# A change to a kernel

A Trainium2 kernel in raw Bass. Each change is traced through the code before it is run; then its result is given, and at the end why.

## The inputs

The reference program's inputs, by name, type and shape:

~~~text
x: float32 [4096, 256]
adj: float32 [4096, 4096]
L0_gnn_W: float32 [256, 256]
L0_gnn_b: float32 [256]
L1_gnn_W: float32 [256, 256]
~~~

## The kernel

This version passes the check below. Parts that the changes do not touch are left out, as marked.

~~~python
from contextlib import ExitStack
import concourse.bass as bass
from concourse import mybir
P = 128
N = 4096
F = 256
T = N // P
C = 4
Q = T // C
W = C * P
CHUNKS = Q * Q
TAIL = Q - 2
K = T // 2
RAW = 3
BYTES = 9
RING = 3
HIDS = 8
BANKS = 8
KT = F // P
G = F + 4
FW = 2 * F + 4
F32 = mybir.dt.float32
# ... lines 23 to 25 left out
ALU = mybir.AluOpType
ACT = mybir.ActivationFunctionType
AXIS = mybir.AxisListType
LN_EPS = 1e-5
EPS = 1e-10
ATANH_MAX = 0.99999988079071044921875
ATANH_TOP = 8.317766166719343
SERIES_BELOW = 0.25
SERIES = [2.0 / (2 * n + 1) for n in range(6)]
HALF_SERIES = [1.0 / (2 * n + 1) for n in range(6)]
GAP_MIN = 2.0 ** -23
SUM_MAX = 2.5
LENGTHS = [(0, 28), (28, 32)]
WEIGHTS = [(0, 8), (8, 16), (16, 24), (24, 28), (28, 32)]
SECOND = [(0, 8), (8, 16), (16, 20), (20, 24), (24, 26), (26, 28), (28, 30), (30, 32)]
def adj_resnorm(nc, x, x_cols, adj_cols, adj_tail, w0, bias, w1, out):
    x_rows = x.rearrange("(q p c) f -> p q (c f)", p=P, c=C)
    out_rows = out.rearrange("(q p c) f -> q p (c f)", p=P, c=C)
    with ExitStack() as ctx:
        def sb(name, shape, dt=F32):
            return ctx.enter_context(nc.sbuf_tensor(name, shape, dt))
        def sem(name):
            return ctx.enter_context(nc.semaphore(name))
        feats = sb("feats", [P, T, FW], F32R)
        nodes = sb("nodes", [P, T, F])
        wide = sb("wide", [P, T * G])
# ... lines 52 to 54 left out
        w0_sb = sb("w0_sb", [P, KT, F])
        w1_sb = sb("w1_sb", [P, KT, F])
        bias_sb = sb("bias_sb", [P, F])
        ident = sb("ident", [P, P])
        x1T_sb = sb("x1T_sb", [P, 2 * F])
        junk = sb("junk", [P, F])
        deg_parts = sb("deg_parts", [P, T, Q])
        stats = sb("stats", [P, T, 6])
        moments = sb("moments", [P, T, 2])
# ... lines 64 to 68 left out
        triple_roots = sb("triple_roots", [P, 3, T])
        below = sb("below", [P, T], U32)
        one = {n: sb(n, [P, T]) for n in (
            "deg", "inv_deg", "ratio", "mx_ss", "nom_ss", "pos_ss", "neg_ss", "x_norm", "v1", "v2", "v3", "arg", "fun",
            "mx_square", "mx_norm", "scale", "gamma1", "den", "den_size", "inv_size", "alpha_size", "positive",
            "sign", "reduced", "gap", "both", "pull", "pulled", "reach", "factor", "variance", "rstd", "warm")}
        xT = wide[:, 0:T * F].rearrange("p (q k i) -> p q k i", q=Q, k=KT)
        x_again = wide[:, 0:T * F].rearrange("p (t f) -> p t f", t=T)
        mx = x_again
        sums = wide[:, :].rearrange("p (t g) -> p t g", t=T)
        hid = nodes[:, T - HIDS:T, :]
        banks = ctx.enter_context(nc.psum_tensor("banks", [P, BANKS, 512], F32))
        acc = banks[:, 0:C, :]
        p_rows = banks[:, C:C + 2, :]
        p_dense = banks[:, C + 2:C + 4, :]
        x1T = [x1T_sb[:, :], w0_sb[:, :, :].rearrange("p k n -> p (k n)")]
        w0_landed = sem("w0_landed")
        first_landed = sem("first_landed")
        bias_landed = sem("bias_landed")
        w1_landed = sem("w1_landed")
        xT_landed = [sem(f"xT_landed{q}") for q in range(Q)]
        x_landed = [sem(f"x_landed{g}") for g in range(4)]
        raw_landed = [sem(f"raw_landed{i}") for i in range(RAW)]
        const_ready = sem("const_ready")
        dense_done = sem("dense_done")
        hid_ready = sem("hid_ready")
        hi_done = sem("hi_done")
        split_done = sem("split_done")
        marked = sem("marked")
        ring_ready = sem("ring_ready")
        chunk_done = sem("chunk_done")
# ... lines 100 to 110 left out
        sums_stored = sem("sums_stored")
# ... lines 112 to 115 left out
        step = sem("step")
# ... lines 117 to 121 left out
        def parts_of(g):
            first, end = SECOND[g]
            if g < len(SECOND) - 1:
                return [slice(first, end)]
            return [slice(first, end - 1), slice(end - 1, end)]
        def end_of_tile(t):
            b, c = divmod(t, C)
            return Q * b + 2 * c + 1 if b >= TAIL else Q * b + Q - 1
        block = ctx.enter_context(nc.Block())
        @block.sync
        def _(sp):
            def load_xT(q):
                sp.dma_start(xT[:, q, :, :], x_cols[q]).then_inc(xT_landed[q], 16)
            def load_chunk(n):
                if RAW <= n < CHUNKS + RAW:
                    sp.wait_ge(marked, n - RAW + 1)
                if n >= CHUNKS + RAW:
                    sp.wait_ge(ring_ready, n - RAW + 1)
                source = adj_cols[(n % CHUNKS) // Q, n % Q]
                if n >= CHUNKS + TAIL * Q:
                    source = adj_tail[n // Q - Q - TAIL, n % Q]
                sp.dma_start(raw[:, n % RAW, :, :], source).then_inc(raw_landed[n % RAW], 16)
            sp.dma_start(xT[:, 0, :, 0:P], x_cols[0, :, :, 0:P]).then_inc(first_landed, 16)
            sp.dma_start(xT[:, 0, :, P:W], x_cols[0, :, :, P:W]).then_inc(xT_landed[0], 16)
            load_xT(1)
            load_chunk(0)
            load_xT(2)
            load_chunk(1)
            load_xT(3)
            load_chunk(2)
            for q in range(4, Q):
                load_xT(q)
            for n in range(RAW, CHUNKS):
                load_chunk(n)
                if n >= 24 and n % 6 == 0 and n < 48:
                    g = (n - 24) // 6
                    if g == 0:
                        sp.wait_ge(dense_done, T)
                    sp.dma_start(x_again[:, 8 * g:8 * (g + 1), :].rearrange("p (q c) f -> p q (c f)", c=C),
                                 x_rows[:, 2 * g:2 * (g + 1), :]).then_inc(x_landed[g], 16)
                if n == 50:
                    sp.dma_start(w1_sb[:, :, :], w1.rearrange("(k p) n -> p k n", p=P)).then_inc(w1_landed, 16)
            for n in range(CHUNKS, 2 * CHUNKS):
                load_chunk(n)
            for q in range(Q - 1):
                sp.wait_ge(rows_out, C * (q + 1))
                sp.dma_start(out_rows[q], nodes[:, C * q:C * (q + 1), :].rearrange("p c f -> p (c f)"))\
                    .then_inc(out_stored, 16)
            for part in parts_of(len(SECOND) - 2) + parts_of(len(SECOND) - 1):
                sp.wait_ge(rows_out, part.stop)
                sp.dma_start(out_rows[Q - 1, :, (part.start % C) * F:((part.stop - 1) % C + 1) * F],
                             nodes[:, part, :].rearrange("p c f -> p (c f)")).then_inc(out_stored, 16)
            sp.wait_ge(out_stored, 16 * (Q - 1 + 3))
        @block.gpsimd
        def _(pool):
            pool.memset(ident[:, :], 0.0).then_inc(const_ready, 1)
            pool.wait_ge(const_ready, 1)
            pool.affine_select(out=ident[:, :], in_=ident[:, :], compare_op=ALU.not_equal, fill=1.0, base=0,
                               pattern=[[-1, P]], channel_multiplier=1).then_inc(const_ready, 1)
            pool.memset(exponents[:, 0, :], -0.5)
            pool.memset(exponents[:, 1, :], 0.5)
            pool.memset(halves[:, :, :], 0.5)
            pool.memset(one["warm"][:, :], 0.5)
            pool.memset(feats[:, :, 2 * F + 1:2 * F + 2].bitcast(F32), 1.0)
            pool.memset(feats[:, :, 2 * F + 3:FW].bitcast(F32), 0.0).then_inc(const_ready, 1)
            for t in range(T):
                pool.wait_ge(hi_done, t + 1)
                pool.tensor_tensor(feats[:, t, F:2 * F], hid[:, t % HIDS, :], feats[:, t, 0:F].bitcast(F32),
                                   ALU.subtract).then_inc(split_done, 1)
            class Asked:
                made = 0
            def power(dst, src, exponent):
                Asked.made += 1
                pool.wait_ge(pow_arg, Asked.made)
                pool.tensor_tensor(dst, src, exponent, ALU.pow).then_inc(pow_done, 1)
            def spread_roots(q):
                at = slice(C * q, C * (q + 1))
                power(roots[:, :, at], spread[:, :, at], exponents[:, :, at])
            def length(g):
                at = slice(*WEIGHTS[g])
                power(one["mx_norm"][:, at], one["mx_square"][:, at], halves[:, 0, at])
            def high_features(q, weights):
                pool.wait_ge(scale_ready, weights)
                pool.wait_ge(chunk_done, CHUNKS - Q + q + 1)
                for t in range(C * q, C * (q + 1)):
                    pool.tensor_scalar(feats[:, t, 0:F], mx[:, t, :], one["scale"][:, t:t + 1], None, ALU.mult)\
                        .then_inc(hi1_done, 1)
            pool.wait_ge(const_ready, 3)
            for q in range(Q - 1):
                spread_roots(q)
            length(0)
            length(1)
            high_features(0, 1)
            high_features(1, 1)
            high_features(2, 2)
            length(2)
            high_features(3, 2)
            high_features(4, 3)
            spread_roots(Q - 1)
            length(3)
            high_features(5, 3)
            high_features(6, 4)
            length(4)
            high_features(7, 5)
            for g in range(len(SECOND)):
                at = slice(*SECOND[g])
                power(triple_roots[:, 0:2, at], triple[:, 0:2, at], halves[:, 0:2, at])
                power(triple_roots[:, 2, at], triple[:, 2, at], halves[:, 2, at])
                for part in parts_of(g):
                    power(one["rstd"][:, part], one["variance"][:, part], exponents[:, 0, part])
        @block.scalar
        def _(act):
            class Asked:
                made, warmed = 0, 0
            def warm(which):
                act.wait_ge(warmed, Asked.warmed) if Asked.warmed else None
                Asked.warmed += 1
                act.activation(one["warm"][:, 1:2], one["warm"][:, 0:1], which).then_inc(warmed, 1)
            def function(at, which, following):
                Asked.made += 1
                act.wait_ge(act_arg, Asked.made)
                act.activation(one["fun"][:, at], one["arg"][:, at], which).then_inc(act_done, 1)
                if following is not None:
                    warm(following)
            def high_part(t):
                act.wait_ge(hid_ready, t + 1)
                act.activation(feats[:, t, 0:F], hid[:, t % HIDS, :], ACT.Copy).then_inc(hi_done, 1)
            def convert(n):
                if n < CHUNKS:
                    act.wait_ge(marked, n + 1)
                    src = marks[:, n % BYTES, :, :]
                else:
                    act.wait_ge(raw_landed[n % RAW], 16 * (n // RAW + 1))
                    src = raw[:, n % RAW, :, :]
                if n >= RING:
                    act.wait_ge(chunk_done, n - RING + 1)
                act.activation(ring[:, n % RING, :, :], src, ACT.Copy).then_inc(ring_ready, 1)
            def wait_tile(b, c):
                if c < C - 1:
                    act.wait_ge(tile_done, (C - 1) * b + c + 1)
                else:
                    act.wait_ge(chunk_done, Q * (b + 1))
            def store_high(b):
                for c in range(C):
                    t = C * b + c
                    wait_tile(b, c)
                    act.activation(nodes[:, t, :], acc[:, c, 0:F], ACT.Copy).then_inc(hi_stored, 1)
            def store_x1T(u):
                act.wait_ge(x1_transposed, u + 1)
                if u > 1:
                    act.wait_ge(mx_done, u - 1)
                act.activation(x1T[u % 2], p_rows[:, u % 2, :], ACT.Copy).then_inc(x1T_stored, 1)
            def store_mx(u):
                act.wait_ge(mx_done, u + 1)
                act.activation(mx[:, 2 * u:2 * u + 2, :], p_dense[:, u % 2, :].rearrange("p (a f) -> p a f", a=2),
                               ACT.Copy).then_inc(mx_stored, 1)
                for h in range(2):
                    act.wait_ge(mx_stored, 3 * u + h + 1)
                    act.activation(junk[:, :], p_dense[:, u % 2, h * F:(h + 1) * F], ACT.Square,
                                   accum_out=one["mx_ss"][:, 2 * u + h:2 * u + h + 1]).then_inc(mx_stored, 1)
            def middle(q, between, then=None):
                if q > 0:
                    store_mx(2 * q - 1)
                store_x1T(2 * q)
                convert(between)
                if then is not None:
                    then()
                store_x1T(2 * q + 1)
                store_mx(2 * q)
            def store_sums(t):
                b, c = divmod(t, C)
                if b < TAIL:
                    wait_tile(Q + b, c)
                else:
                    act.wait_ge(chunk_done, CHUNKS + end_of_tile(t) + 1)
                act.activation(sums[:, t, :], acc[:, c, 0:G], ACT.Copy).then_inc(sums_stored, 1)
            def rectify(g):
                act.wait_ge(signs_ready, g + 1)
                for t in range(*SECOND[g]):
                    act.activation(sums[:, t, 0:F], sums[:, t, 0:F], ACT.Relu, scale=one["sign"][:, t:t + 1])\
                        .then_inc(rectified, 1)
            act.dma_start(w0_sb[:, :, :], w0.rearrange("(k p) n -> p k n", p=P)).then_inc(w0_landed, 16)
            act.dma_start(bias_sb[:, :], bias.rearrange("(a n) -> a n", a=1).broadcast_to((P, F)))\
                .then_inc(bias_landed, 16)
            act.wait_ge(const_ready, 3)
            warm(ACT.Copy)
            for q in range(Q):
                for t in range(C * q, C * (q + 1)):
                    high_part(t)
                if q < RING:
                    convert(q)
            for n in range(RING, CHUNKS - 6):
                convert(n)
                if n % Q == 1 and n > Q:
                    store_high(n // Q - 1)
            warm(ACT.Ln)
            for q in range(4):
                middle(q, CHUNKS - 6 + q)
            middle(4, CHUNKS - 2, lambda: function(slice(*LENGTHS[0]), ACT.Ln, ACT.Tanh))
            function(slice(*WEIGHTS[0]), ACT.Tanh, None)
            function(slice(*WEIGHTS[1]), ACT.Tanh, None)
            middle(5, CHUNKS - 1)
            middle(6, CHUNKS)
            function(slice(*WEIGHTS[2]), ACT.Tanh, None)
            store_mx(2 * 7 - 1)
            store_high(Q - 1)
            convert(CHUNKS + 1)
            convert(CHUNKS + 2)
            convert(CHUNKS + 3)
            convert(CHUNKS + 4)
            function(slice(*WEIGHTS[3]), ACT.Tanh, ACT.Ln)
            store_x1T(14)
            store_x1T(15)
            function(slice(*LENGTHS[1]), ACT.Ln, ACT.Tanh)
            store_mx(14)
            convert(CHUNKS + 5)
            store_mx(15)
            function(slice(*WEIGHTS[4]), ACT.Tanh, ACT.Ln)
            convert(CHUNKS + 6)
            convert(CHUNKS + 7)
            for m in range(Q, CHUNKS + 4):
                if m < CHUNKS:
                    convert(CHUNKS + m)
                for g, (first, end) in enumerate(SECOND):
                    at = slice(first, end)
                    if m == end_of_tile(end - 1) + 4:
                        rectify(g)
                        function(at, ACT.Ln, ACT.Tanh)
                        if end - first < 8:
                            function(at, ACT.Tanh, ACT.Ln if g < len(SECOND) - 1 else None)
                    if m == end_of_tile(end - 1) + 6 and end - first == 8:
                        function(at, ACT.Tanh, ACT.Ln)
                for t in range(T):
                    if m == end_of_tile(t) + 2:
                        store_sums(t)
        @block.tensor
        def _(pe):
            def hidden(t):
                q, c = divmod(t, C)
                if t == 0:
                    pe.wait_ge(first_landed, 16)
                elif t == 1 or c == 0:
                    pe.wait_ge(xT_landed[q], 16)
                if t >= BANKS:
                    pe.wait_ge(hid_ready, t - BANKS + 1)
                for k in range(KT):
                    last = pe.matmul(banks[:, t % BANKS, 0:F], xT[:, q, k, c * P:(c + 1) * P], w0_sb[:, k, :],
                                     start=(k == 0), stop=(k == KT - 1))
                last.then_inc(dense_done, 1)
            def chunk0(n, between):
                b, q = divmod(n, Q)
                pe.wait_ge(ring_ready, n + 1)
                if b == 0:
                    pe.wait_ge(split_done, C * (q + 1))
                for i in range(C):
                    if q == 0:
                        if b == 0:
                            pe.wait_ge(hid_ready, T - BANKS + i + 1)
                        else:
                            pe.wait_ge(sum_ready, C * (b - 1) + i + 1)
                    for c in range(C):
                        last = pe.matmul(acc[:, i, :], ring[:, n % RING, c, i * P:(i + 1) * P],
                                         feats[:, C * q + c, 0:2 * F],
                                         start=(q == 0 and c == 0), stop=(q == Q - 1 and c == C - 1))
                    if i == C - 1:
                        last.then_inc(chunk_done, 1)
                    elif q == Q - 1:
                        last.then_inc(tile_done, 1)
                    between(i)
            def chunk1(m, between):
                b, q = divmod(m, Q)
                n = CHUNKS + m
# ... lines 394 to 396 left out
                for i in range(C):
                    if q == 0:
                        if b == 0:
                            pe.wait_ge(sum_ready, C * (Q - 1) + i + 1)
                        else:
                            pe.wait_ge(sums_stored, C * (b - 1) + i + 1)
                    for c in range(C):
                        t = C * q + c
# ... lines 405 to 409 left out
                    if i == C - 1:
                        last.then_inc(chunk_done, 1)
                    elif q == Q - 1:
                        last.then_inc(tile_done, 1)
                    between(i)
            def chunk1_by_tile(m):
# ... lines 416 to 419 left out
                if half == 0:
                    pe.wait_ge(sums_stored, C * (b - 1) + i + 1)
                by_tile = ring[:, n % RING, :, :].rearrange("p c w -> p (c w)")
                for k in range(K):
# ... lines 424 to 426 left out
                    last = pe.matmul(acc[:, i, 0:F], columns, feats[:, t, 0:F], start=False, stop=(t == T - 1))
                last.then_inc(chunk_done, 1)
            def transpose_x1(u):
                pe.wait_ge(x1_ready, 2 * u + 2)
                if u > 1:
                    pe.wait_ge(x1T_stored, u - 1)
                for h in range(2):
                    for k in range(KT):
                        last = pe.transpose(p_rows[:, u % 2, h * F + k * P:h * F + (k + 1) * P],
                                            nodes[:, 2 * u + h, k * P:(k + 1) * P], ident[:, :])
                last.then_inc(x1_transposed, 1)
            def dense1(u):
                pe.wait_ge(x1T_stored, u + 1)
                if u > 1:
                    pe.wait_ge(mx_stored, 3 * (u - 1))
                for h in range(2):
                    for k in range(KT):
                        last = pe.matmul(p_dense[:, u % 2, h * F:(h + 1) * F],
                                         x1T[u % 2][:, h * F + k * P:h * F + (k + 1) * P], w1_sb[:, k, :],
                                         start=(k == 0), stop=(k == KT - 1))
                last.then_inc(mx_done, 1)
            def nothing(i):
                pass
            def middle(q):
                def between(i):
                    if i < 2:
                        transpose_x1(2 * q + i)
                    else:
                        dense1(2 * q + i - 2)
                return between
            pe.wait_ge(const_ready, 2)
            for _ in range(6):
                pe.matmul(banks[:, BANKS - 1, 0:P], ident[:, :], ident[:, :], start=True, stop=True)
            pe.wait_ge(w0_landed, 16)
            for t in range(T):
                hidden(t)
            pe.wait_ge(const_ready, 3)
            for n in range(CHUNKS - Q):
                chunk0(n, nothing)
# ... lines 466 to 474 left out
        def _(dve):
            class Steps:
                made = 0
            def link(ins):
                Steps.made += 1
                ins.then_inc(step, 1)
                dve.wait_ge(step, Steps.made)
            class Asked:
                pow, act = 0, 0
            def ask_power():
                Asked.pow += 1
                dve.sem_inc(pow_arg, 1)
                return Asked.pow
            def ask_function():
                Asked.act += 1
                dve.sem_inc(act_arg, 1)
                return Asked.act
            def hidden(t):
                dve.wait_ge(dense_done, t + 1)
                if t >= HIDS:
                    dve.wait_ge(split_done, t - HIDS + 1)
                dve.tensor_tensor(hid[:, t % HIDS, :], banks[:, t % BANKS, 0:F], bias_sb[:, :], ALU.add)\
                    .then_inc(hid_ready, 1)
            def mark(n):
                b, q = divmod(n, Q)
                dve.wait_ge(raw_landed[n % RAW], 16 * (n // RAW + 1))
                if n >= BYTES:
                    dve.wait_ge(ring_ready, n - BYTES + 1)
                for c in range(C):
                    last = dve.tensor_scalar(marks[:, n % BYTES, c, :], raw[:, n % RAW, c, :], 0.0, None,
                                             ALU.not_equal, ALU.add,
                                             accum_out=deg_parts[:, C * q + c, b:b + 1])
                last.then_inc(marked, 1)
            def add_low(b, columns=range(C)):
                for c in columns:
                    t = C * b + c
                    dve.wait_ge(hi_stored, t + 1)
                    dve.tensor_tensor(nodes[:, t, :], acc[:, c, F:2 * F], nodes[:, t, :], ALU.add)\
                        .then_inc(sum_ready, 1)
            def degrees():
                dve.wait_ge(marked, CHUNKS)
                link(dve.tensor_reduce(one["deg"][:, :], deg_parts[:, :, :], axis=AXIS.X, op=ALU.add))
                link(dve.reciprocal(one["inv_deg"][:, :], one["deg"][:, :]))
            def moments_of(tiles):
                for t in tiles:
                    last = dve.bn_stats(stats[:, t, :], nodes[:, t, :])
                link(last)
                for t in tiles:
                    last = dve.bn_aggr(moments[:, t, :], stats[:, t, :])
                link(last)
            def residual0(t):
                return dve.scalar_tensor_tensor(out=nodes[:, t, :], in0=nodes[:, t, :],
                                                scalar=one["inv_deg"][:, t:t + 1], in1=x_again[:, t, :],
                                                op0=ALU.mult, op1=ALU.add)
            def residuals(q):
                dve.wait_ge(x_landed[q // 2], 16)
                dve.wait_ge(sum_ready, C * (q + 1))
                for t in range(C * q, C * (q + 1)):
                    last = residual0(t)
                link(last)
            def spreads(q):
                at = slice(C * q, C * (q + 1))
                moments_of(range(C * q, C * (q + 1)))
                dve.tensor_scalar(spread[:, 1, at], moments[:, at, 1], float(F), 1e-38, ALU.mult, ALU.max)
                link(dve.tensor_scalar(spread[:, 0, at], moments[:, at, 1], LN_EPS, None, ALU.add))
                return ask_power()
            def normalised(q, asked, columns=range(C)):
                dve.wait_ge(pow_done, asked)
                for t in [C * q + c for c in columns]:
                    dve.tensor_scalar(nodes[:, t, :], nodes[:, t, :], moments[:, t, 0:1], roots[:, 0, t:t + 1],
                                      ALU.subtract, ALU.mult).then_inc(x1_ready, 1)
            def ask_artanh(at, a):
                def c(n):
                    return one[n][:, at]
# ... lines 549 to 563 left out
            def artanh2(at, asked):
                dve.wait_ge(act_done, asked)
                link(dve.copy_predicated(one["fun"][:, at], below[:, at], one["v3"][:, at]))
            def x1_lengths(g):
                at = slice(*LENGTHS[g])
                xn = one["x_norm"][:, at]
                link(dve.tensor_tensor(xn, roots[:, 1, at], roots[:, 0, at], ALU.mult))
                link(dve.tensor_scalar(xn, xn, EPS, None, ALU.max))
                return ask_artanh(at, xn)
            def x1_ratio(g, asked):
                at = slice(*LENGTHS[g])
                artanh2(at, asked)
                link(dve.reciprocal(one["v1"][:, at], one["x_norm"][:, at]))
                link(dve.scalar_tensor_tensor(out=one["ratio"][:, at], in0=one["fun"][:, at], scalar=0.5,
                                              in1=one["v1"][:, at], op0=ALU.mult, op1=ALU.mult))
            def mx_lengths(g):
                first, end = WEIGHTS[g]
                at = slice(first, end)
                dve.wait_ge(mx_stored, 3 * end // 2)
                link(dve.tensor_scalar(one["mx_square"][:, at], one["mx_ss"][:, at], EPS * EPS, None, ALU.max))
                return ask_power()
            def weigh(g, asked):
                at = slice(*WEIGHTS[g])
                def c(n):
                    return one[n][:, at]
                dve.wait_ge(pow_done, asked)
                link(dve.tensor_tensor(c("arg"), c("mx_norm"), c("ratio"), ALU.mult))
                tanh = ask_function()
# ... lines 592 to 600 left out
                link(dve.tensor_scalar(c("v2"), c("v2"), 2.0, 1e-15, ALU.mult, ALU.max))
                dve.tensor_scalar(c("gamma1"), c("v2"), 1.0, None, ALU.subtract).then_inc(step, 1)
                Steps.made += 1
                link(dve.tensor_tensor(c("scale"), c("v1"), c("v2"), ALU.mult))
                dve.sem_inc(scale_ready, 1)
            def low_features(q):
                at = slice(C * q, C * (q + 1))
                dve.wait_ge(chunk_done, CHUNKS - Q + q + 1)
                link(dve.tensor_copy(feats[:, at, 2 * F], one["gamma1"][:, at]))
                dve.tensor_tensor(feats[:, at, 2 * F + 2], one["gamma1"][:, at], feats[:, at, 2 * F].bitcast(F32),
                                  ALU.subtract)
                for t in range(C * q, C * (q + 1)):
                    dve.wait_ge(hi1_done, t + 1)
                    last = dve.scalar_tensor_tensor(out=feats[:, t, F:2 * F], in0=mx[:, t, :],
                                                    scalar=one["scale"][:, t:t + 1],
                                                    in1=feats[:, t, 0:F].bitcast(F32),
                                                    op0=ALU.mult, op1=ALU.subtract)
                last.then_inc(feats_ready, 1)
            dve.wait_ge(bias_landed, 16)
            for q in range(Q):
                for t in range(C * q, C * (q + 1)):
                    hidden(t)
                if q < 6:
                    mark(q)
            for n in range(6, CHUNKS):
                mark(n)
                if n % Q == Q - 1 and n >= 2 * Q - 1 and n < CHUNKS - 1:
                    add_low(n // Q - 1)
            degrees()
            residuals(0)
            asked = spreads(0)
            add_low(Q - 2, range(0, C - 1))
            normalised(0, asked, range(0, 2))
# ... lines 634 to 667 left out
            weigh(4, m4)
            low_features(7)
            def begin(ins):
                Steps.made += 1
                ins.then_inc(step, 1)
                return Steps.made
            def positive_square(t):
                dve.wait_ge(sums_stored, t + 1)
                return dve.scalar_tensor_tensor(out=x1T[0][:, (t % 2) * F:(t % 2 + 1) * F], in0=sums[:, t, 0:F],
                                                scalar=0.0, in1=sums[:, t, 0:F], op0=ALU.max, op1=ALU.mult,
                                                accum_out=one["pos_ss"][:, t:t + 1])
            def negative_square(t):
                return dve.scalar_tensor_tensor(out=x1T[1][:, (t % 2) * F:(t % 2 + 1) * F], in0=sums[:, t, 0:F],
                                                scalar=0.0, in1=sums[:, t, 0:F], op0=ALU.min, op1=ALU.mult,
                                                accum_out=one["neg_ss"][:, t:t + 1])
            def midpoint(g):
                first, end = SECOND[g]
                at = slice(first, end)
                t_root, s_root, part_root = [triple_roots[:, i, at] for i in range(3)]
                def c(n):
                    return one[n][:, at]
                alpha = sums[:, at, F + 1]
                for t in range(first, end - 1):
                    positive_square(t)
                    last = negative_square(t)
                    if t % 2 == 1:
                        link(last)
                link(last)
                dve.wait_ge(sums_stored, end)
                den = begin(dve.tensor_tensor(c("den"), sums[:, at, F], sums[:, at, F + 2], ALU.add))
                positive_square(end - 1)
                dve.wait_ge(step, den)
                dve.tensor_scalar(c("positive"), c("den"), 0.0, None, ALU.is_ge)
                dve.scalar_tensor_tensor(out=c("alpha_size"), in0=alpha, scalar=-1.0, in1=alpha,
                                         op0=ALU.mult, op1=ALU.max)
                size = begin(dve.scalar_tensor_tensor(out=c("den_size"), in0=c("den"), scalar=-1.0, in1=c("den"),
                                                      op0=ALU.mult, op1=ALU.max))
                negative_square(end - 1)
                dve.wait_ge(step, size)
                dve.scalar_tensor_tensor(out=c("sign"), in0=alpha, scalar=0.0, in1=c("positive"),
                                         op0=ALU.is_ge, op1=ALU.is_equal)
                link(dve.tensor_scalar(c("den_size"), c("den_size"), EPS, None, ALU.max))
                link(dve.reciprocal(c("inv_size"), c("den_size")))
                dve.tensor_tensor(c("nom_ss"), c("pos_ss"), c("neg_ss"), ALU.add)
                dve.tensor_scalar(below[:, at], c("sign"), 0.0, None, ALU.is_gt)
                dve.tensor_scalar(c("sign"), c("sign"), 0.5, None, ALU.subtract).then_inc(signs_ready, 1)
                link(dve.tensor_tensor(c("v2"), c("inv_size"), c("inv_size"), ALU.mult))
                link(dve.scalar_tensor_tensor(out=c("v2"), in0=c("v2"), scalar=-1.0, in1=c("nom_ss"),
                                              op0=ALU.mult, op1=ALU.mult))
                dve.tensor_scalar(triple[:, 1, at], c("v2"), -1.0, 4.0 * EPS * EPS, ALU.mult, ALU.max)
                link(dve.tensor_scalar(triple[:, 0, at], c("v2"), 1.0, EPS, ALU.add, ALU.max))
                roots_asked = ask_power()
                link(dve.copy_predicated(c("neg_ss"), below[:, at], c("pos_ss")))
# ... lines 721 to 731 left out
                gap = begin(dve.scalar_tensor_tensor(out=c("both"), in0=t_root, scalar=1.0, in1=s_root,
                                                     op0=ALU.add, op1=ALU.add))
                pull = begin(dve.reciprocal(c("pull"), s_root))
                dve.wait_ge(step, gap)
                gap = begin(dve.tensor_scalar(c("gap"), c("gap"), GAP_MIN, None, ALU.max))
                dve.scalar_tensor_tensor(out=c("v3"), in0=c("v3"), scalar=HALF_SERIES[0], in1=s_root,
                                         op0=ALU.add, op1=ALU.mult)
                dve.wait_ge(step, gap)
                link(dve.reciprocal(c("gap"), c("gap")))
                link(dve.scalar_tensor_tensor(out=c("arg"), in0=c("both"), scalar=SUM_MAX, in1=c("gap"),
# ... lines 742 to 760 left out
                link(dve.tensor_tensor(c("factor"), c("fun"), c("v2"), ALU.mult))
            def residual1(t):
                dve.wait_ge(rectified, t + 1)
                return dve.scalar_tensor_tensor(out=nodes[:, t, :], in0=sums[:, t, 0:F],
                                                scalar=one["factor"][:, t:t + 1], in1=nodes[:, t, :],
                                                op0=ALU.mult, op1=ALU.add)
            def mapped(g):
                asked = []
                for part in parts_of(g):
                    for t in range(part.start, part.stop):
                        last = residual1(t)
                    link(last)
                    moments_of(range(part.start, part.stop))
                    link(dve.tensor_scalar(one["variance"][:, part], moments[:, part, 1], LN_EPS, None, ALU.add))
                    asked.append(ask_power())
                return asked
            def last_norm(g, asked):
                for part, power in zip(parts_of(g), asked):
                    dve.wait_ge(pow_done, power)
                    for t in range(part.start, part.stop):
                        dve.tensor_scalar(nodes[:, t, :], nodes[:, t, :], moments[:, t, 0:1], one["rstd"][:, t:t + 1],
                                          ALU.subtract, ALU.mult).then_inc(rows_out, 1)
# ... lines 783 to 785 left out
_INS = ["x", "adj", "L0_gnn_W", "L0_gnn_b", "L1_gnn_W"]
def kernel(**inputs):
    import numpy as _np
    import concourse.bacc as _bacc
    from concourse import mybir as _mybir
    from concourse.bass_utils import run_bass_kernel_spmd as _run
    nc = _bacc.Bacc("TRN2", target_bir_lowering=False, num_devices=1, dynamic_dma_scratch_size=512)
    x, adj, w0, bias, w1 = [_np.asarray(inputs[n]) for n in _INS]
    laid = {
        "x": x,
        "x_cols": x.reshape(Q, P, C, KT, P).transpose(0, 4, 3, 2, 1).reshape(Q, P, KT, W),
        "adj_cols": adj.reshape(Q, P, C, Q, P, C).transpose(0, 3, 4, 5, 2, 1).reshape(Q, Q, P, C, W),
        "adj_tail": adj.reshape(Q, P, C, 2, Q // 2, P, C)[TAIL:].transpose(0, 2, 3, 5, 4, 6, 1)
        .reshape(Q - TAIL, Q, P, C, W),
        "w0": w0,
        "bias": bias,
        "w1": w1,
    }
    arrays, args = {}, []
    for name, a in laid.items():
        a = _np.ascontiguousarray(a)
        arrays[f"in_{name}_dram"] = a
        args.append(nc.dram_tensor(f"in_{name}_dram", a.shape, _mybir.dt.from_np(a.dtype), kind="ExternalInput").ap())
    args.append(nc.dram_tensor("out_0_dram", (N, F), F32, kind="ExternalOutput").ap())
# ... lines 810 to 813 left out
~~~

## The check

Each version is built for the chip and then run in the instruction-level simulator with its race detector on. The run must end, and the outputs must be finite and agree with the reference within bounds. A version can fail by a data race, a semaphore race, a deadlock, NaN or inf, wrong values, a read of memory that it has not written, or a refusal by the build. The simulator fills memory that was never written with NaN and refuses most reads of bytes that still belong to an earlier tile.

## Change 1, to the kernel above

~~~diff
--- before.py
+++ after.py
@@ -72,7 +72,7 @@
             "deg", "inv_deg", "ratio", "mx_ss", "nom_ss", "pos_ss", "neg_ss", "x_norm", "v1", "v2", "v3", "arg", "fun",
             "mx_square", "mx_norm", "scale", "gamma1", "den", "den_size", "inv_size", "alpha_size", "positive",
             "sign", "reduced", "gap", "both", "pull", "pulled", "reach", "factor", "variance", "rstd", "warm")}
-        xT = wide[:, 0:T * F].rearrange("p (q k i) -> p q k i", q=Q, k=KT)
+        xT = wide[:, 0:T * F].rearrange("p (q c k i) -> p q c k i", q=Q, c=C, k=KT)
         x_again = wide[:, 0:T * F].rearrange("p (t f) -> p t f", t=T)
         mx = x_again
         sums = wide[:, :].rearrange("p (t g) -> p t g", t=T)
@@ -90,6 +90,7 @@
         x_landed = [sem(f"x_landed{g}") for g in range(4)]
         raw_landed = [sem(f"raw_landed{i}") for i in range(RAW)]
         const_ready = sem("const_ready")
+        ones_ready = sem("ones_ready")
         dense_done = sem("dense_done")
         hid_ready = sem("hid_ready")
         hi_done = sem("hi_done")
@@ -131,7 +132,7 @@
         @block.sync
         def _(sp):
             def load_xT(q):
-                sp.dma_start(xT[:, q, :, :], x_cols[q]).then_inc(xT_landed[q], 16)
+                sp.dma_start(xT[:, q, :, :, :], x_cols[q]).then_inc(xT_landed[q], 16)
             def load_chunk(n):
                 if RAW <= n < CHUNKS + RAW:
                     sp.wait_ge(marked, n - RAW + 1)
@@ -141,15 +142,16 @@
                 if n >= CHUNKS + TAIL * Q:
                     source = adj_tail[n // Q - Q - TAIL, n % Q]
                 sp.dma_start(raw[:, n % RAW, :, :], source).then_inc(raw_landed[n % RAW], 16)
-            sp.dma_start(xT[:, 0, :, 0:P], x_cols[0, :, :, 0:P]).then_inc(first_landed, 16)
-            sp.dma_start(xT[:, 0, :, P:W], x_cols[0, :, :, P:W]).then_inc(xT_landed[0], 16)
+            sp.dma_start(xT[:, 0, 0:2, :, :], x_cols[0, :, 0:2, :, :]).then_inc(first_landed, 16)
+            sp.dma_start(xT[:, 0, 2:C, :, :], x_cols[0, :, 2:C, :, :]).then_inc(xT_landed[0], 16)
             load_xT(1)
+            load_xT(2)
             load_chunk(0)
-            load_xT(2)
+            load_xT(3)
             load_chunk(1)
-            load_xT(3)
+            load_xT(4)
             load_chunk(2)
-            for q in range(4, Q):
+            for q in range(5, Q):
                 load_xT(q)
             for n in range(RAW, CHUNKS):
                 load_chunk(n)
@@ -279,14 +281,16 @@
                     act.wait_ge(mx_stored, 3 * u + h + 1)
                     act.activation(junk[:, :], p_dense[:, u % 2, h * F:(h + 1) * F], ACT.Square,
                                    accum_out=one["mx_ss"][:, 2 * u + h:2 * u + h + 1]).then_inc(mx_stored, 1)
-            def middle(q, between, then=None):
+            def middle(q, between, before=None, after=None):
                 if q > 0:
                     store_mx(2 * q - 1)
                 store_x1T(2 * q)
+                if before is not None:
+                    before()
                 convert(between)
-                if then is not None:
-                    then()
                 store_x1T(2 * q + 1)
+                if after is not None:
+                    after()
                 store_mx(2 * q)
             def store_sums(t):
                 b, c = divmod(t, C)
@@ -298,18 +302,18 @@
             def rectify(g):
                 act.wait_ge(signs_ready, g + 1)
                 for t in range(*SECOND[g]):
-                    act.activation(sums[:, t, 0:F], sums[:, t, 0:F], ACT.Relu, scale=one["sign"][:, t:t + 1])\
+                    source = acc[:, C - 1, 0:F] if t == T - 1 else sums[:, t, 0:F]
+                    act.activation(sums[:, t, 0:F], source, ACT.Relu, scale=one["sign"][:, t:t + 1])\
                         .then_inc(rectified, 1)
-            act.dma_start(w0_sb[:, :, :], w0.rearrange("(k p) n -> p k n", p=P)).then_inc(w0_landed, 16)
+            act.dma_start(w0_sb[:, :, :], w0).then_inc(w0_landed, 16)
             act.dma_start(bias_sb[:, :], bias.rearrange("(a n) -> a n", a=1).broadcast_to((P, F)))\
                 .then_inc(bias_landed, 16)
             act.wait_ge(const_ready, 3)
             warm(ACT.Copy)
-            for q in range(Q):
-                for t in range(C * q, C * (q + 1)):
-                    high_part(t)
-                if q < RING:
-                    convert(q)
+            for t in range(T):
+                high_part(t)
+                if t in (13, 19, 25):
+                    convert((t - 13) // 6)
             for n in range(RING, CHUNKS - 6):
                 convert(n)
                 if n % Q == 1 and n > Q:
@@ -317,10 +321,9 @@
             warm(ACT.Ln)
             for q in range(4):
                 middle(q, CHUNKS - 6 + q)
-            middle(4, CHUNKS - 2, lambda: function(slice(*LENGTHS[0]), ACT.Ln, ACT.Tanh))
+            middle(4, CHUNKS - 2, after=lambda: function(slice(*LENGTHS[0]), ACT.Ln, ACT.Tanh))
             function(slice(*WEIGHTS[0]), ACT.Tanh, None)
-            function(slice(*WEIGHTS[1]), ACT.Tanh, None)
-            middle(5, CHUNKS - 1)
+            middle(5, CHUNKS - 1, before=lambda: function(slice(*WEIGHTS[1]), ACT.Tanh, None))
             middle(6, CHUNKS)
             function(slice(*WEIGHTS[2]), ACT.Tanh, None)
             store_mx(2 * 7 - 1)
@@ -329,15 +332,15 @@
             convert(CHUNKS + 2)
             convert(CHUNKS + 3)
             convert(CHUNKS + 4)
+            convert(CHUNKS + 5)
+            store_x1T(14)
             function(slice(*WEIGHTS[3]), ACT.Tanh, ACT.Ln)
-            store_x1T(14)
             store_x1T(15)
             function(slice(*LENGTHS[1]), ACT.Ln, ACT.Tanh)
             store_mx(14)
-            convert(CHUNKS + 5)
             store_mx(15)
+            convert(CHUNKS + 6)
             function(slice(*WEIGHTS[4]), ACT.Tanh, ACT.Ln)
-            convert(CHUNKS + 6)
             convert(CHUNKS + 7)
             for m in range(Q, CHUNKS + 4):
                 if m < CHUNKS:
@@ -351,7 +354,7 @@
                             function(at, ACT.Tanh, ACT.Ln if g < len(SECOND) - 1 else None)
                     if m == end_of_tile(end - 1) + 6 and end - first == 8:
                         function(at, ACT.Tanh, ACT.Ln)
-                for t in range(T):
+                for t in range(T - 1):
                     if m == end_of_tile(t) + 2:
                         store_sums(t)
         @block.tensor
@@ -360,12 +363,12 @@
                 q, c = divmod(t, C)
                 if t == 0:
                     pe.wait_ge(first_landed, 16)
-                elif t == 1 or c == 0:
+                elif t == 2 or c == 0 and q > 0:
                     pe.wait_ge(xT_landed[q], 16)
                 if t >= BANKS:
                     pe.wait_ge(hid_ready, t - BANKS + 1)
                 for k in range(KT):
-                    last = pe.matmul(banks[:, t % BANKS, 0:F], xT[:, q, k, c * P:(c + 1) * P], w0_sb[:, k, :],
+                    last = pe.matmul(banks[:, t % BANKS, 0:F], xT[:, q, c, k, :], w0_sb[:, k, :],
                                      start=(k == 0), stop=(k == KT - 1))
                 last.then_inc(dense_done, 1)
             def chunk0(n, between):
@@ -454,9 +457,10 @@
                     else:
                         dense1(2 * q + i - 2)
                 return between
+            pe.wait_ge(ones_ready, 1)
+            for _ in range(7):
+                pe.matmul(banks[:, BANKS - 1, 0:P], junk[:, 0:P], junk[:, P:F], start=True, stop=True)
             pe.wait_ge(const_ready, 2)
-            for _ in range(6):
-                pe.matmul(banks[:, BANKS - 1, 0:P], ident[:, :], ident[:, :], start=True, stop=True)
             pe.wait_ge(w0_landed, 16)
             for t in range(T):
                 hidden(t)
@@ -495,16 +499,17 @@
                     dve.wait_ge(split_done, t - HIDS + 1)
                 dve.tensor_tensor(hid[:, t % HIDS, :], banks[:, t % BANKS, 0:F], bias_sb[:, :], ALU.add)\
                     .then_inc(hid_ready, 1)
-            def mark(n):
+            def mark(n, columns=range(C)):
                 b, q = divmod(n, Q)
                 dve.wait_ge(raw_landed[n % RAW], 16 * (n // RAW + 1))
                 if n >= BYTES:
                     dve.wait_ge(ring_ready, n - BYTES + 1)
-                for c in range(C):
+                for c in columns:
                     last = dve.tensor_scalar(marks[:, n % BYTES, c, :], raw[:, n % RAW, c, :], 0.0, None,
                                              ALU.not_equal, ALU.add,
                                              accum_out=deg_parts[:, C * q + c, b:b + 1])
-                last.then_inc(marked, 1)
+                if C - 1 in columns:
+                    last.then_inc(marked, 1)
             def add_low(b, columns=range(C)):
                 for c in columns:
                     t = C * b + c
@@ -616,15 +621,20 @@
                                                     in1=feats[:, t, 0:F].bitcast(F32),
                                                     op0=ALU.mult, op1=ALU.subtract)
                 last.then_inc(feats_ready, 1)
+            dve.memset(junk[:, :], 1.0).then_inc(ones_ready, 1)
             dve.wait_ge(bias_landed, 16)
-            for q in range(Q):
-                for t in range(C * q, C * (q + 1)):
-                    hidden(t)
-                if q < 6:
-                    mark(q)
-            for n in range(6, CHUNKS):
+            parts = 0
+            for t in range(T):
+                hidden(t)
+                if t >= HIDS and t % 3 != 1:
+                    n, c = divmod(parts, C)
+                    mark(n, [c])
+                    parts += 1
+            for n in range(parts // C, CHUNKS):
                 mark(n)
-                if n % Q == Q - 1 and n >= 2 * Q - 1 and n < CHUNKS - 1:
+                if n == 13:
+                    add_low(0)
+                if n % Q == Q - 1 and 3 * Q - 1 <= n < CHUNKS - 1:
                     add_low(n // Q - 1)
             degrees()
             residuals(0)
@@ -671,14 +681,17 @@
                 Steps.made += 1
                 ins.then_inc(step, 1)
                 return Steps.made
+            def row_sums(t):
+                return acc[:, C - 1, 0:F] if t == T - 1 else sums[:, t, 0:F]
             def positive_square(t):
-                dve.wait_ge(sums_stored, t + 1)
-                return dve.scalar_tensor_tensor(out=x1T[0][:, (t % 2) * F:(t % 2 + 1) * F], in0=sums[:, t, 0:F],
-                                                scalar=0.0, in1=sums[:, t, 0:F], op0=ALU.max, op1=ALU.mult,
+                if t < T - 1:
+                    dve.wait_ge(sums_stored, t + 1)
+                return dve.scalar_tensor_tensor(out=x1T[0][:, (t % 2) * F:(t % 2 + 1) * F], in0=row_sums(t),
+                                                scalar=0.0, in1=row_sums(t), op0=ALU.max, op1=ALU.mult,
                                                 accum_out=one["pos_ss"][:, t:t + 1])
             def negative_square(t):
-                return dve.scalar_tensor_tensor(out=x1T[1][:, (t % 2) * F:(t % 2 + 1) * F], in0=sums[:, t, 0:F],
-                                                scalar=0.0, in1=sums[:, t, 0:F], op0=ALU.min, op1=ALU.mult,
+                return dve.scalar_tensor_tensor(out=x1T[1][:, (t % 2) * F:(t % 2 + 1) * F], in0=row_sums(t),
+                                                scalar=0.0, in1=row_sums(t), op0=ALU.min, op1=ALU.mult,
                                                 accum_out=one["neg_ss"][:, t:t + 1])
             def midpoint(g):
                 first, end = SECOND[g]
@@ -693,24 +706,31 @@
                     if t % 2 == 1:
                         link(last)
                 link(last)
-                dve.wait_ge(sums_stored, end)
+                if end < T:
+                    dve.wait_ge(sums_stored, end)
+                else:
+                    dve.wait_ge(chunk_done, 2 * CHUNKS)
+                    link(dve.tensor_copy(sums[:, T - 1, F:G], acc[:, C - 1, F:G]))
                 den = begin(dve.tensor_tensor(c("den"), sums[:, at, F], sums[:, at, F + 2], ALU.add))
                 positive_square(end - 1)
                 dve.wait_ge(step, den)
-                dve.tensor_scalar(c("positive"), c("den"), 0.0, None, ALU.is_ge)
+                begin(dve.scalar_tensor_tensor(out=c("den_size"), in0=c("den"), scalar=-1.0, in1=c("den"),
+                                               op0=ALU.mult, op1=ALU.max))
+                positive = begin(dve.tensor_scalar(c("positive"), c("den"), 0.0, None, ALU.is_ge))
                 dve.scalar_tensor_tensor(out=c("alpha_size"), in0=alpha, scalar=-1.0, in1=alpha,
                                          op0=ALU.mult, op1=ALU.max)
-                size = begin(dve.scalar_tensor_tensor(out=c("den_size"), in0=c("den"), scalar=-1.0, in1=c("den"),
-                                                      op0=ALU.mult, op1=ALU.max))
+                dve.wait_ge(step, positive)
+                size = begin(dve.scalar_tensor_tensor(out=c("sign"), in0=alpha, scalar=0.0, in1=c("positive"),
+                                                      op0=ALU.is_ge, op1=ALU.is_equal))
+                dve.wait_ge(step, size)
+                size = begin(dve.tensor_scalar(c("den_size"), c("den_size"), EPS, None, ALU.max))
+                dve.tensor_scalar(below[:, at], c("sign"), 0.0, None, ALU.is_gt)
                 negative_square(end - 1)
                 dve.wait_ge(step, size)
-                dve.scalar_tensor_tensor(out=c("sign"), in0=alpha, scalar=0.0, in1=c("positive"),
-                                         op0=ALU.is_ge, op1=ALU.is_equal)
-                link(dve.tensor_scalar(c("den_size"), c("den_size"), EPS, None, ALU.max))
-                link(dve.reciprocal(c("inv_size"), c("den_size")))
+                size = begin(dve.reciprocal(c("inv_size"), c("den_size")))
                 dve.tensor_tensor(c("nom_ss"), c("pos_ss"), c("neg_ss"), ALU.add)
-                dve.tensor_scalar(below[:, at], c("sign"), 0.0, None, ALU.is_gt)
                 dve.tensor_scalar(c("sign"), c("sign"), 0.5, None, ALU.subtract).then_inc(signs_ready, 1)
+                dve.wait_ge(step, size)
                 link(dve.tensor_tensor(c("v2"), c("inv_size"), c("inv_size"), ALU.mult))
                 link(dve.scalar_tensor_tensor(out=c("v2"), in0=c("v2"), scalar=-1.0, in1=c("nom_ss"),
                                               op0=ALU.mult, op1=ALU.mult))
@@ -764,7 +784,28 @@
                 return dve.scalar_tensor_tensor(out=nodes[:, t, :], in0=sums[:, t, 0:F],
                                                 scalar=one["factor"][:, t:t + 1], in1=nodes[:, t, :],
                                                 op0=ALU.mult, op1=ALU.add)
+            def last_pair():
+                t, u = T - 2, T - 1
+                first = begin(residual1(t))
+                second = begin(residual1(u))
+                dve.wait_ge(step, first)
+                link(dve.bn_stats(stats[:, t, :], nodes[:, t, :]))
+                first = begin(dve.bn_aggr(moments[:, t, :], stats[:, t, :]))
+                dve.wait_ge(step, second)
+                second = begin(dve.bn_stats(stats[:, u, :], nodes[:, u, :]))
+                dve.wait_ge(step, first)
+                first = begin(dve.tensor_scalar(one["variance"][:, t:t + 1], moments[:, t, 1:2], LN_EPS, None, ALU.add))
+                dve.wait_ge(step, second)
+                second = begin(dve.bn_aggr(moments[:, u, :], stats[:, u, :]))
+                dve.wait_ge(step, first)
+                asked = [ask_power()]
+                dve.wait_ge(step, second)
+                link(dve.tensor_scalar(one["variance"][:, u:u + 1], moments[:, u, 1:2], LN_EPS, None, ALU.add))
+                asked.append(ask_power())
+                return asked
             def mapped(g):
+                if g == len(SECOND) - 1:
+                    return last_pair()
                 asked = []
                 for part in parts_of(g):
                     for t in range(part.start, part.stop):
@@ -793,11 +834,11 @@
     x, adj, w0, bias, w1 = [_np.asarray(inputs[n]) for n in _INS]
     laid = {
         "x": x,
-        "x_cols": x.reshape(Q, P, C, KT, P).transpose(0, 4, 3, 2, 1).reshape(Q, P, KT, W),
+        "x_cols": x.reshape(Q, P, C, KT, P).transpose(0, 4, 2, 3, 1),
         "adj_cols": adj.reshape(Q, P, C, Q, P, C).transpose(0, 3, 4, 5, 2, 1).reshape(Q, Q, P, C, W),
         "adj_tail": adj.reshape(Q, P, C, 2, Q // 2, P, C)[TAIL:].transpose(0, 2, 3, 5, 4, 6, 1)
         .reshape(Q - TAIL, Q, P, C, W),
-        "w0": w0,
+        "w0": w0.reshape(KT, P, F).transpose(1, 0, 2),
         "bias": bias,
         "w1": w1,
     }
~~~

### Trace

1. Hunks in order.
 - `xT` becomes 5-D (q, c, k, i) over the same bytes of `wide`.
 - New semaphore `ones_ready`.
 - sync: `load_xT`, the two first loads (c 0:2 and 2:4), and the order of `load_xT`/`load_chunk`.
 - scalar: `middle` gets `before`/`after`; `rectify` reads `acc[:, C-1, 0:F]` (PSUM bank 3) for t = 31; `w0` is loaded as laid out; converts 0..2 are placed by t; functions and converts are reordered; `store_sums(31)` is gone.
 - tensor: wait at t == 2, new xT index, warm-up from `junk` into bank 7.
 - vector: `mark` by columns, `junk` memset, mark/hidden interleave, `add_low(0)` at n == 13, `row_sums`, `midpoint` reordered, `last_pair`.
 - host: `x_cols` and `w0` layouts.

2. Layouts. `x_cols` is x reshaped (Q, P, C, KT, P) and transposed (0, 4, 2, 3, 1), giving [q, feature-in-k, c, k, node]. `xT[:, q, c, k, :]` is then [128 features, 128 nodes], the stationary operand wanted. `w0.reshape(KT, P, F).transpose(1, 0, 2)` is [p, k, n], equal to the old rearrange. The shapes agree on both sides of each DMA. x is split at c = 2: tiles 0 and 1 need `first_landed`, t = 2 waits for `xT_landed[0]`, and t = 4, 8, ... wait for their own q. Every read is covered.

3. Warm-up. `dve.memset(junk[:, :], 1.0).then_inc(ones_ready, 1)` precedes the seven matmuls through `pe.wait_ge(ones_ready, 1)`. They write bank 7; `hidden(7)` writes it later on the same engine with `start=True`. The memset precedes the `bias_landed` wait, so nothing can block it. The `const_ready` wait of 2 stays on the tensor queue, ahead of the transposes that use `ident`.

4. Mark interleave. For t from 8 to 31, t % 3 == 1 excludes 10, 13, 16, 19, 22, 25, 28, 31, so 16 parts remain, exactly chunks 0..3. Chunk 0 is at t = 8, 9, 11, 12; chunk 1 at 14, 15, 17, 18; chunk 2 at 20, 21, 23, 24; chunk 3 at 26, 27, 29, 30. `convert(0)` on scalar follows `high_part(13)`, needing `marked` 1, which comes after `hidden(12)`; that needs `split_done` 5, long available. `convert(1)` at 19 and `convert(2)` at 25 close the same way. The next loop begins at `parts // C` = 4. Does `marked` still count one per chunk? `if C - 1 in columns` gives one increment, on column 3, after the others on the same queue.

5. `add_low(0)` at n = 13 waits for `hi_stored` 1..4, from `store_high(0)` after `convert(9)`. That convert needs `marked` 10 and `chunk_done` 7, neither depending on this add. Tensor chunk 8 needs `sum_ready`, supplied here. Later, n = 23 gives `add_low(1)`, as before; no block is lost.

6. Scalar reorder. The function requests keep their order L0, W0, W1, W2, W3, L1, W4, so `act_arg` counts still match. `convert(CHUNKS + 5)` now precedes `store_x1T(14)` and needs `chunk_done` 67. Whether the tensor queue can reach that first depends on left-out lines 466 to 474; W1's new place depends on left-out lines 634 to 667. No finding rests on them.

7. Removal of `store_sums(31)`. `sums_stored` now ends at 31. Tensor's waits reach at most C*6 + 4 = 28. The vector wait for end = 32 became `dve.wait_ge(chunk_done, 2 * CHUNKS)`, matching the former `CHUNKS + end_of_tile(31) + 1` = 64 + 63 + 1 = 128. `positive_square(31)` skips its wait but follows that one. `link(dve.tensor_copy(sums[:, T - 1, F:G], ...))` fills den and alpha's columns before `den`.

8. Bank 3 between engines: can scalar's `rectify(7)` read it while vector does? Scalar waits for `signs_ready` 8, whose increment is on the `sign` subtract, after both squares on the vector queue. The Trainium skill's PSUM page calls that queue strict FIFO, and the increment fires on the completion of its instruction, so the squares precede scalar's read. Tensor has finished at 128. No collision is shown.

9. Operand legality of the squares at t = 31: `in0=row_sums(t)` and `in1=row_sums(t)` are both `acc[:, 3, 0:F]`. The Trainium skill's PSUM page says that a VectorE instruction may take at most one tensor input from PSUM, and that a second is read as zeros with no error. That would make `pos_ss` and `neg_ss` of tile 31 zero. Whether the build refuses this or the simulator models it, no printed line says. It is a real fault, of uncertain form.

10. `midpoint` waits, traced with step values for one group. Let `den` be S+1. After `wait_ge(step, den)` come den_size (S+2), positive (S+3), alpha_size, a wait for S+3, sign (S+4), a wait for S+4, the den_size max (S+5), `below`, then `negative_square(end - 1)` without an increment. Next `dve.wait_ge(step, size)` waits for S+5, which was issued before `negative_square`. Then reciprocal (S+6), and at once `dve.tensor_tensor(c("nom_ss"), c("pos_ss"), c("neg_ss"), ALU.add)`.

11. Is `neg_ss[:, end - 1]` complete there? It is `accum_out` of `negative_square`. The only wait between is for S+5, which says nothing of an instruction behind it. In the old code `link(... den_size ... max)` and `link(reciprocal)` came after `negative_square` and covered it; both became `begin`, and the wait for S+6 now stands after `nom_ss`. The Trainium skill's VectorE page says that the DRAIN does not make a same-engine read-after-write safe and that a semaphore is needed. It adds that one intervening op removed the staleness measured, and the reciprocal intervenes; that is a measurement, not an ordering a detector sees. So write and read of `neg_ss` are unordered, in all eight groups.

12. The rest of that block: `pos_ss` is covered by the wait for S+3, `den_size` by S+5, `inv_size` by S+6, and `nom_ss` by the link on the first `v2`. `below` reads `sign` after S+4.

13. `last_pair`: residual1(30), residual1(31), and each bn_stats, bn_aggr and variance follows a wait on its producer's step. `ask_power` for tile 30 follows `first`, and for 31 follows the link. Two requests match the two parts of g = 7. It closes.

14. Weighing. The `neg_ss` read in step 11 is unordered on every schedule and first occurs in group 0 of `midpoint`. The two-PSUM operand in step 9 could be refused earlier, at the build, or give wrong values later, but no printed line shows a refusal. The forecast is that the race detector reports a data race on `neg_ss`, with a build refusal as the next likeliest result.

Verdict before the run: it fails with a data race (chance of passing: 10 in 100).

### Result

The version was refused by the build.

~~~text
AssertionError: scalar_tensor_tensor: in0 and in1 cannot both be in PSUM; an instruction reads at most one non-scalar input from PSUM (copy one to SBUF first)
  line 478, in adj_resnorm: @block.vector
  line 825, in _: midpoint(g)
  line 715, in midpoint: positive_square(end - 1)
  line 689, in positive_square: return dve.scalar_tensor_tensor(out=x1T[0][:, (t % 2) * F:(t % 2 + 1) * F], in0=row_sums(t),
~~~

## Trying a fix

Step 9 found it: `positive_square(31)` gives `scalar_tensor_tensor` `acc` as `in0` and `in1`; `negative_square` likewise. An SBUF copy must feed `in1`; widening the existing copy keeps `store_sums(31)` away. Step 11's `neg_ss` read is mended too: `nom_ss` moves behind the reciprocal's wait.

~~~diff
--- before.py
+++ after.py
@@ -688,9 +688,9 @@
                     dve.wait_ge(sums_stored, t + 1)
                 return dve.scalar_tensor_tensor(out=x1T[0][:, (t % 2) * F:(t % 2 + 1) * F], in0=row_sums(t),
-                                                scalar=0.0, in1=row_sums(t), op0=ALU.max, op1=ALU.mult,
+                                                scalar=0.0, in1=sums[:, t, 0:F], op0=ALU.max, op1=ALU.mult,
                                                 accum_out=one["pos_ss"][:, t:t + 1])
             def negative_square(t):
                 return dve.scalar_tensor_tensor(out=x1T[1][:, (t % 2) * F:(t % 2 + 1) * F], in0=row_sums(t),
-                                                scalar=0.0, in1=row_sums(t), op0=ALU.min, op1=ALU.mult,
+                                                scalar=0.0, in1=sums[:, t, 0:F], op0=ALU.min, op1=ALU.mult,
                                                 accum_out=one["neg_ss"][:, t:t + 1])
             def midpoint(g):
@@ -711,5 +711,5 @@
                 else:
                     dve.wait_ge(chunk_done, 2 * CHUNKS)
-                    link(dve.tensor_copy(sums[:, T - 1, F:G], acc[:, C - 1, F:G]))
+                    link(dve.tensor_copy(sums[:, T - 1, :], acc[:, C - 1, 0:G]))
                 den = begin(dve.tensor_tensor(c("den"), sums[:, at, F], sums[:, at, F + 2], ALU.add))
                 positive_square(end - 1)
@@ -729,7 +729,7 @@
                 dve.wait_ge(step, size)
                 size = begin(dve.reciprocal(c("inv_size"), c("den_size")))
-                dve.tensor_tensor(c("nom_ss"), c("pos_ss"), c("neg_ss"), ALU.add)
                 dve.tensor_scalar(c("sign"), c("sign"), 0.5, None, ALU.subtract).then_inc(signs_ready, 1)
                 dve.wait_ge(step, size)
+                dve.tensor_tensor(c("nom_ss"), c("pos_ss"), c("neg_ss"), ALU.add)
                 link(dve.tensor_tensor(c("v2"), c("inv_size"), c("inv_size"), ALU.mult))
                 link(dve.scalar_tensor_tensor(out=c("v2"), in0=c("v2"), scalar=-1.0, in1=c("nom_ss"),
~~~

Each square now takes one PSUM input at most, and the linked copy precedes both. The copy overlaps `mx` tile 31, whose readers are finished: `low_features(7)` waited for `hi1_done` 32, which covers `high_features(7)`, and its own reads are covered by the links in `midpoint` that come before the copy. `rectify` overwrites the copied row only after `signs_ready` 8. The wait on the reciprocal now also covers `neg_ss`. The remaining risk is the scalar reorder around `convert(CHUNKS + 5)`, which rests on left-out tensor lines and could deadlock; a pass is likelier. Chance of passing: 83 in 100.

The patched version passed the check.

The run confirms that the patch cures the refusal and that the reordered scalar queue completes in the simulator; the patched version was not run on a chip. No run tested the `nom_ss` move alone, so the race on `neg_ss` stays unproven. The price is that `nom_ss` is issued only after the wait on the reciprocal, and that the copy takes `G` columns where it took four. Reading `sums` as `in0` too would also mend the squares.

## Why change 1 failed

The deciding rule stands in the message and in the Trainium skill's PSUM page: a VectorE instruction may take at most one tensor input from PSUM. Both inputs being the same bytes does not exempt the call. In the kernel before the change these calls were legal because both inputs were `sums`, in SBUF, and `store_sums` had copied each tile there before the vector queue's wait on `sums_stored` let it be read.

On a chip. The build refuses this version, so no program exists and nothing reaches a chip.

The trace in hindsight. Step 9 quoted the right operands and the right rule, then left the form open: "Whether the build refuses this or the simulator models it, no printed line says." It did not weigh that the operand spaces are fixed when the instruction is made, so a builder can refuse them before anything runs. Step 14 then ranked the race first, although a build refusal is met before any race.

The reading of the waits in steps 10 and 11 holds in the code: the wait for S+5 does not cover `negative_square(end - 1)`. No run shows a race there: change 1 was refused by the build, and the patched version had `nom_ss` moved already. In the patched version `nom_ss` stands behind the wait for the reciprocal, an instruction issued after the square on the same queue. That is the inference by which step 11 says that the old links covered it.

To carry over. When a change moves the source of a VectorE instruction from SBUF to PSUM, count the tensor inputs that now lie in PSUM, counting an AP passed as both `in0` and `in1` twice. Rank a break of that rule as a build refusal, ahead of any race.
